# A change to a kernel

A Trainium2 kernel in Tile. Each change is traced through the code before it is run; then its result is given, and at the end why.

## The kernel

This version passes the check below. Parts that the changes do not touch are left out, as marked.

~~~python
from contextlib import ExitStack
import concourse.bass as bass
import concourse.tile as tile
from concourse import mybir
from concourse.masks import make_identity
from concourse._compat import with_exitstack
F32 = mybir.dt.float32
AF = mybir.ActivationFunctionType
ALU = mybir.AluOpType
AX = mybir.AxisListType
PSUM = bass.MemoryType.PSUM
DRAM = bass.MemoryType.DRAM
GROUPS = 32
GN_EPS = 1e-5
DECAY = 0.6
GAIN = 0.4
LN0_EPS = 1e-5
LN1_EPS = 1e-6
def rsqrt_eps(nc, pool, out, var, eps, neg_half, tag):
    rows, n = out.shape
    t = pool.tile([rows, n], F32, tag=tag, name=tag)
    nc.vector.tensor_scalar(t, var, eps, None, ALU.add)
    nc.gpsimd.tensor_tensor(out, t, neg_half[:rows, :n], ALU.pow)
def norm_steps(nc, pool, psum, tag, st, avg, count, neg_half):
# ... lines 25 to 27 left out
    rb = pool.tile([n, 2], F32, tag="gn_rb", name="gn_rb")
    t = {}
    def bank():
        return psum.tile([128, 512], F32, tag=tag, name="gn_ps")
    def means():
        ms = pool.tile([rows, n], F32, tag="gn_ms", name="gn_ms")
        nc.vector.tensor_reduce(ms, sv[:, :, :, 1], AX.X, ALU.add)
        t["ps"] = ps = bank()
        nc.tensor.matmul(ps[:, :n], avg, ms, start=True, stop=True)
        nc.tensor.matmul(ps[:n, n : n + 1], ms, avg[:, 0:1], start=True, stop=True)
    def squares():
        gm = pool.tile([rows, n], F32, tag="gn_gm", name="gn_gm")
        nc.vector.tensor_scalar(gm, t["ps"][:rows, :n], 1.0 / sub, None, ALU.mult)
        t["mean"] = mean = pool.tile([n, 1], F32, tag="gn_mean", name="gn_mean")
        nc.vector.tensor_scalar(mean, t["ps"][:n, n : n + 1], -1.0 / sub, None, ALU.mult)
        d = pool.tile([rows, n, sub], F32, tag="gn_d", name="gn_d", bufs=1)
# ... lines 44 to 50 left out
        ds = pool.tile([rows, n], F32, tag="gn_ds", name="gn_ds")
# ... lines 52 to 54 left out
    def powers():
        ve = pool.tile([n, 1], F32, tag="gn_ve", name="gn_ve")
        nc.vector.tensor_scalar(ve, t["ps"][:n, 0:1], 1.0 / sub, GN_EPS, ALU.mult, ALU.add)
        nc.gpsimd.tensor_tensor(rb[:, 0:1], ve, neg_half[:n, 0:1], ALU.pow)
    def shift():
        nc.vector.tensor_tensor(rb[:, 1:2], t["mean"], rb[:, 0:1], ALU.mult)
    return [means, squares, powers, shift], rb
@with_exitstack
def conv_blocks_kernel(
# ... lines 64 to 79 left out
    w1: bass.AP,
    b1: bass.AP,
    gamma: bass.AP,
    out: bass.AP,
):
    nc = tc.nc
    B, S, _, D = x.shape
    C = W_in.shape[1]
    EXP = w0.shape[1]
    assert x.shape[2] == S and D == 2 * S and C % 128 == 0 and EXP % 128 == 0
    NC = C // 128
    NE = EXP // 128
    GB = min(4, B)
    NG = B // GB
    L = 2 * S - 1
    GS = D // GROUPS
    const = ctx.enter_context(tc.tile_pool(name="const", bufs=1))
    dram = ctx.enter_context(tc.tile_pool(name="dram", bufs=1, space=DRAM))
    P_d = dram.tile([C, B, S, S], F32, name="P_d")
    M_d = dram.tile([S, C, B, S], F32, name="M_d")
    BP = B // 2
    PH = 3
    WV = S // PH
    X1_d = dram.tile([BP * S * PH + 1, D, WV, 2], F32, name="X1_d")
    NV = 2
    WQ = WV // NV
    Y_d = dram.tile([S * PH, BP, NV, D, 2 * WQ], F32, name="Y_d")
    Z0_d = dram.tile([C, 4 * 64 + 2], F32, name="Z0_d")
    HB = 21
    ZO = PH * (HB - 4)
    ZS = ZO + PH * 7
    ZW = 2 * ZS + 64
    Z1_d = dram.tile([D, PH, ZW + 64], F32, name="Z1_d")
    Z2_d = dram.tile([D, 64, ZW], F32, name="Z2_d")
    ident = const.tile([128, 128], F32, name="ident")
    make_identity(nc, ident)
    avg = const.tile([S, 128], F32, name="avg")
    nc.vector.memset(avg, 1.0 / S)
    neg_half = const.tile([128, 64], F32, name="neg_half")
    nc.vector.memset(neg_half, -0.5)
    ones = const.tile([64, 128], F32, name="ones")
    nc.vector.memset(ones, 1.0)
    with (
        tc.tile_pool(name="zprep", bufs=1) as zp,
        tc.tile_pool(name="zpsum", bufs=1, space=PSUM) as zps,
    ):
        k0 = zp.tile([128, NC, 3, 3], F32, name="k0")
        nc.sync.dma_start(
            k0.rearrange("p m a b -> p m (a b)"),
            conv_w.rearrange("(m p) o a b -> p m (o a b)", p=128),
        )
        z0 = zp.tile([128, NC, 4 * 64 + 2], F32, name="z0")
# ... lines 132 to 138 left out
        k1 = zp.tile([49, D], F32, name="k1")
        nc.sync.dma_start(k1, dw_kernel.rearrange("a b o c -> (a b) (o c)"))
        kps = zps.tile([128, 512], F32, name="kps")
        k1t = zp.tile([S, 2, 7, 7], F32, name="k1t")
# ... lines 143 to 146 left out
        z1 = zp.tile([S, 2, PH, ZW + 64], F32, name="z1")
# ... lines 148 to 169 left out
        pad = zp.tile([S, D * WV * 2 // S], F32, name="pad")
# ... lines 171 to 174 left out
    WA = 8
    DH = D - 128
# ... lines 177 to 182 left out
    with ExitStack() as ph:
        cp = ph.enter_context(tc.tile_pool(name="a_const", bufs=1))
        xp = ph.enter_context(tc.tile_pool(name="a_x", bufs=2))
        sp = ph.enter_context(tc.tile_pool(name="a_small", bufs=2))
        tp = ph.enter_context(tc.tile_pool(name="a_t", bufs=2))
        op = ph.enter_context(tc.tile_pool(name="a_out", bufs=3))
        ps_t = ph.enter_context(tc.tile_pool(name="a_ps_t", bufs=2, space=PSUM))
        ps_m = ph.enter_context(tc.tile_pool(name="a_ps_m", bufs=2 * NC, space=PSUM))
        win = cp.tile([128, 3, C], F32, name="win")
        for p, k, c in spans:
            nc.scalar.dma_start(win[p, k], W_in[c])
        bin_ = cp.tile([128, NC], F32, name="bin_")
        with nc.allow_non_contiguous_dma(reason="one bias per partition"):
            nc.scalar.dma_start(bin_, b_in.rearrange("(m p) -> p m", p=128))
        member = cp.tile([GROUPS, 2, GROUPS, GS], F32, name="member")
# ... lines 198 to 203 left out
        NL = 6
        NS = 3
        def load_a(t, b, q):
            w = slice(q * S // NL, (q + 1) * S // NL)
            nc.sync.dma_start(t[:, w, :], x[b, :, w, :])
        def stats_a(ximg):
            st = sp.tile([S, GROUPS, NS, 6], F32, tag="gn_st", name="gn_st")
            n = S // NS
            def step(i, g):
                nc.vector.bn_stats(
                    st[:, g, i], ximg[:, i * n : (i + 1) * n, g * GS : (g + 1) * GS]
                )
            last, rb = norm_steps(nc, sp, ps_t, "pt", st, avg, n * GS // 2, neg_half)
            cols = sp.tile([128, 3, 2], F32, tag="cols", name="cols")
            held = []
            def spread():
                ps = ps_t.tile([128, 512], F32, tag="pt", name="ps_col")
                for k, lo in enumerate((0, 128, DH)):
                    nc.tensor.matmul(
                        ps[:, 2 * k : 2 * k + 2],
                        memberf[:, lo : lo + 128],
                        rb,
                        start=True,
                        stop=True,
                    )
                held.append(ps)
            def keep():
                nc.vector.tensor_copy(cols.rearrange("p k a -> p (k a)"), held[0][:, 0:6])
            bn = [lambda i=i, g=g: step(i, g) for i in range(NS) for g in range(GROUPS)]
            return bn, last + [spread, keep], cols
        def turn(ximg, cols, t, xT, k):
            xw = ximg[:, t * WA : (t + 1) * WA].rearrange("p (j i) c -> p j (i c)", i=2)
            pt = ps_t.tile([128, WA // 2, S], F32, tag="pt", name="pt")
            for j in range(WA // 2):
                nc.tensor.transpose(
                    pt[:, j], xw[:, j, k * 128 : (k + 1) * 128], ident[:S, :S]
                )
            sc, bi = cols[:, k, 0:1], cols[:, k, 1:2]
            if k == 1:
                nc.vector.tensor_scalar(xT[:, k], pt, sc, bi, ALU.mult, ALU.add)
            else:
                nc.scalar.activation(xT[:, k], pt, AF.Identity, bias=bi, scale=sc)
        def project_full(xT):
            pms = {}
            for m in range(NC):
                for q in range(2):
                    pms[m, q] = ps_m.tile([128, WA // 2, S], F32, tag="pm", name="pm")
# ... lines 251 to 257 left out
            return pms
        def project_rest(xT, pms, po):
            for m in range(NC):
                for q in range(2):
# ... lines 262 to 280 left out
        def image(b):
            images[b] = t = xp.tile([S, S, D], F32, tag="ximg", name=f"ximg_{b}")
            return t
        with tc.manual_schedule():
# ... lines 285 to 290 left out
            xT = tp.tile([128, 3, WA // 2, S], F32, tag="xT", name="xT")
            for k in range(3):
                turn(ximg, cols, 0, xT, k)
            for b in range(B):
# ... lines 295 to 298 left out
                for t in range(n_t):
                    if more and t < NL:
                        load_a(nxt, b + 1, t)
                    def ahead(n):
                        if more and t >= 3:
                            for _ in range(n):
                                if bn:
                                    bn.pop(0)()
                    def end(n):
                        if more and t >= n_t - 2:
                            for _ in range(n):
                                last.pop(0)()
                    cur = xT
                    to = (ximg, cols, t + 1) if t + 1 < n_t else (nxt, nxt_cols, 0)
                    if t + 1 < n_t or more:
                        xT = tp.tile([128, 3, WA // 2, S], F32, tag="xT", name="xT")
# ... lines 315 to 317 left out
                    po = op.tile([128, NC, WA, S], F32, tag="po", name="po")
# ... lines 319 to 339 left out
    CC = 4
    HW = S // 2
    SQ = 1.0 - DECAY * DECAY
    KAPPA = 1.0 / (0.25 * GAIN * SQ)
    with ExitStack() as ph:
        cp = ph.enter_context(tc.tile_pool(name="b_const", bufs=1))
        ip = ph.enter_context(tc.tile_pool(name="b_in", bufs=3))
        wp = ph.enter_context(tc.tile_pool(name="b_work", bufs=3))
        op = ph.enter_context(tc.tile_pool(name="b_out", bufs=3))
        ps_c = ph.enter_context(tc.tile_pool(name="b_ps_c", bufs=1, space=PSUM))
        ps_l = ph.enter_context(tc.tile_pool(name="b_ps_l", bufs=4, space=PSUM))
        ps_a = ph.enter_context(tc.tile_pool(name="b_ps_a", bufs=2, space=PSUM))
        decay = ps_c.tile([128, B, S], F32, name="decay")
# ... lines 353 to 355 left out
        mix = cp.tile([128, 128], F32, name="mix")
        with tc.tile_pool(name="b_prep", bufs=1) as pp:
            dec = pp.tile([S, S], F32, name="dec")
            nc.vector.memset(dec, DECAY)
            nc.vector.memset(dec[:, 0:1], 0.0)
            up = pp.tile([S, S], F32, name="up")
            down = pp.tile([S, S], F32, name="down")
# ... lines 363 to 379 left out
        def load_b(i):
            c0 = i * CC
            band = ip.tile([128, CC, 3, 64], F32, tag="band", name=f"band0_{i}")
            pin = ip.tile([128, CC, B, S], F32, tag="pin", name=f"pin_{i}")
# ... lines 384 to 402 left out
        def conv_b(band, pin, c):
            loc = wp.tile([128, NG, GB * S], F32, tag="loc", name="loc")
            pls = [ps_l.tile([128, GB, S], F32, tag="pl", name="pl") for _ in range(2)]
# ... lines 406 to 424 left out
        def mix_b(loc, mo, c):
            for q in range(NG):
                pa = ps_a.tile([128, GB * S], F32, tag="pa", name="pa")
                nc.tensor.matmul(pa, mix, loc[:, q], start=True, stop=True)
                nc.scalar.copy(mo[:, c, q], pa)
        def scan_down(loc):
            z = wp.tile([128, NG, GB * S], F32, tag="z", name="z", bufs=4)
            zf = z.rearrange("p q n -> p (q n)")
            nc.vector.tensor_tensor_scan(
                zf, decay_f, loc.rearrange("p q n -> p (q n)"), 0.0, ALU.mult, ALU.add
            )
            ends = zf.rearrange("p (b h) -> p b h", h=S)[:, :, S - 1]
            nc.gpsimd.tensor_scalar(ends, ends, 1.0 / SQ, None, ALU.mult)
            return z
        def scan_up(z):
            zf = z.rearrange("p q n -> p (q n)")[:, ::-1]
            nc.vector.tensor_tensor_scan(zf, decay_f, zf, 0.0, ALU.mult, ALU.add)
        with tc.manual_schedule():
            loads = {0: load_b(0), 1: load_b(1)}
            locs, zs, mos = {}, {}, {}
            for n in range(C + 2):
                if n < C:
                    i, c = divmod(n, CC)
                    if c == 0:
# ... lines 449 to 451 left out
                        mos[i] = op.tile([128, CC, NG, GB * S], F32, tag="mo", name=f"mo_{i}")
# ... lines 453 to 472 left out
    WB = 2
    NH = PH
    WC = S // NH
    s1_pool = ExitStack()
    s1 = s1_pool.enter_context(tc.tile_pool(name="s1", bufs=1)).tile(
        [128, 2, 2, BP, GROUPS], F32, name="s1"
    )
    with ExitStack() as ph:
        cp = ph.enter_context(tc.tile_pool(name="c_const", bufs=1))
        xp = ph.enter_context(tc.tile_pool(name="c_x", bufs=2))
        ip = ph.enter_context(tc.tile_pool(name="c_in", bufs=4))
        sp = ph.enter_context(tc.tile_pool(name="c_small", bufs=2))
        ps_s = ph.enter_context(tc.tile_pool(name="c_ps_s", bufs=1, space=PSUM))
        ps_t = ph.enter_context(tc.tile_pool(name="c_ps_t", bufs=3, space=PSUM))
        ps_o = ph.enter_context(tc.tile_pool(name="c_ps_o", bufs=4, space=PSUM))
        wc = cp.tile([128, NC, D + 1], F32, name="wc")
        nc.vector.memset(wc, 1.0 / C)
        cst = cp.tile([S, D], F32, name="cst")
        with tc.tile_pool(name="c_prep", bufs=1) as pp:
            wo = pp.tile([128, NC, D], F32, name="wo")
            nc.sync.dma_start(wo, W_out.rearrange("(m p) d -> p m d", p=128))
            gb = pp.tile([128, 2, NC], F32, name="gb")
# ... lines 495 to 497 left out
            bo = pp.tile([S, D], F32, name="bo")
            nc.sync.dma_start(bo, b_out.partition_broadcast(S))
            mean_w = pp.tile([128, 128], F32, name="mean_w")
            nc.vector.memset(mean_w, 1.0 / C)
            lnb = pp.tile([128, NC, S], F32, name="lnb")
            ps = ps_s.tile([128, 512], F32, tag="gn_ps", name="ps_w")
# ... lines 504 to 517 left out
        def load_c(u):
# ... lines 519 to 522 left out
            mt = ip.tile([128, NC, WB, 2, S], F32, tag="mt", name="mt")
            for m in range(NC):
                nc.sync.dma_start(
                    mt[:, m].rearrange("c w b h -> c w (b h)"),
                    M_d[S - we : S - w : PH, m * 128 : (m + 1) * 128, b, :].rearrange(
                        "w c b h -> c w (b h)"
                    ),
                )
            xr = ip.tile([S, 2, WB, D], F32, tag="xr", name="xr", bufs=5)
            for i in range(2):
                nc.sync.dma_start(xr[:, i], x[2 * bp + i, :, w:we:PH, :])
            return mt, xr
        def block_c(mt, po, var, j, b):
            pt = ps_t.tile([128, C], F32, tag="pt", name="pt")
            lhs = [mt[:, m, WB - 1 - j, b, :] for m in range(NC)]
            for m in range(NC):
                nc.tensor.transpose(pt[:S, m * 128 : (m + 1) * 128], lhs[m], ident)
            for m in range(NC):
                nc.tensor.matmul(
                    po[:S, b], lhs[m], wc[:, m], start=(m == 0), stop=(m == NC - 1)
                )
            mean = sp.tile([S, 1], F32, tag="mean", name="mean", bufs=4)
            nc.scalar.copy(mean, po[:S, b, D:])
            sq = sp.tile([S, C], F32, tag="sq", name="sq", bufs=1)
            k = 2 * j + b
            nc.scalar.activation(
                sq, pt[:S], AF.Square, bias=mean, scale=-1.0, accum_out=var[:, k : k + 1]
            )
        def scale_c(var):
            ve = sp.tile([S, 2 * WB], F32, tag="ve", name="ve")
            nc.vector.tensor_scalar(ve, var, 1.0 / C, LN0_EPS * KAPPA**2, ALU.mult, ALU.add)
            rs = sp.tile([S, 2 * WB], F32, tag="rs", name="rs")
            nc.gpsimd.tensor_tensor(rs, ve, neg_half[:S, : 2 * WB], ALU.pow)
            return rs
        def finish_c(x1c, w, pos, rs, xr):
            for j in range(WB):
                for b in range(2):
                    k = 2 * j + b
                    nc.vector.scalar_tensor_tensor(
                        x1c[:, :, w + j, b],
                        pos[j][:S, b, :D],
                        rs[:, k : k + 1],
                        xr[:, b, j],
                        ALU.mult,
                        ALU.add,
                    )
        def group_steps(x1c, k, i):
            bp, part = divmod(k, NH)
            n = part * NS + i
            if n == 0:
                gn[0] = sp.tile([S, 2 * GROUPS, NH * NS, 6], F32, tag="gn_st", name="gn_st", bufs=1)
            st = gn[0]
            w = slice(i * WC // NS, (i + 1) * WC // NS)
            def step(b, g):
                nc.vector.bn_stats(
                    st[:, b * GROUPS + g, n], x1c[:, g * GS : (g + 1) * GS, w, b]
                )
            bn = [lambda b=b, g=g: step(b, g) for g in range(GROUPS) for b in range(2)]
            per = -(-len(bn) // (n_s - 1))
            steps = [bn[j : j + per] for j in range(0, len(bn), per)]
            if n < NH * NS - 1:
                return steps
            last, rb = norm_steps(nc, sp, ps_s, "gn_ps", st, avg, GS * WC // NS // 2, neg_half)
            held = []
            def spread():
                dg = sp.tile([2 * GROUPS, 2, 2 * GROUPS], F32, tag="gn_dg", name="gn_dg", bufs=1)
                for a in range(2):
                    nc.vector.tensor_scalar(
                        dg[:, a],
                        ident[: 2 * GROUPS, : 2 * GROUPS],
                        rb[:, a : a + 1],
                        None,
                        ALU.mult,
                    )
                ps = ps_s.tile([128, 512], F32, tag="gn_ps", name="ps_s1")
                nc.tensor.matmul(
                    ps[:, : 4 * GROUPS],
                    ones[: 2 * GROUPS],
                    dg.rearrange("p a g -> p (a g)"),
                    start=True,
                    stop=True,
                )
                held.append(ps)
            def keep():
                nc.vector.tensor_copy(
                    s1[:, :, :, bp],
                    held[0][:, : 4 * GROUPS].rearrange("p (a b g) -> p a b g", a=2, b=2),
                )
            return steps + [[step] for step in last + [spread, keep]]
        def store_c(x1c, k, q):
            c = slice(q * D // NX, (q + 1) * D // NX)
            bp, p = divmod(k, NH)
            r = bp * S * PH
            nc.sync.dma_start(X1_d[r + p : r + S * PH : PH, c], x1c[:, c])
        NS = 2
        NX = 16
        n_c = WC // WB
        n_s = n_c // NS
        n_u = BP * NH * n_c
        gn = [None]
        ahead = [load_c(0), load_c(1), load_c(2)]
        held = x1c = None
        steps, stores = [], []
        with tc.manual_schedule():
            for u in range(n_u + 1):
                if u + 3 < n_u:
                    ahead.append(load_c(u + 3))
                if stores:
                    stores.pop(0)()
                if held is not None:
                    rs = scale_c(held[1])
                if u < n_u:
                    mt, xr = ahead.pop(0)
                    nc.gpsimd.tensor_tensor(
                        xr.rearrange("p b w c -> p (b w) c"),
                        xr.rearrange("p b w c -> p (b w) c"),
                        cst.unsqueeze(1).to_broadcast([S, 2 * WB, D]),
                        ALU.add,
                    )
                    var = sp.tile([S, 2 * WB], F32, tag="var", name="var")
                    pos = [ps_o.tile([128, 2, D + 1], F32, tag="po", name="po") for _ in range(WB)]
                    for j in range(WB):
                        for b in range(2):
                            block_c(mt, pos[j], var, j, b)
                if steps:
                    for step in steps.pop(0):
                        step()
                if held is not None:
                    k, t = divmod(u - 1, n_c)
                    if t == 0:
                        x1c = xp.tile([S, D, WC, 2], F32, tag="x1c", name="x1c")
                    finish_c(x1c, t * WB, held[0], rs, held[2])
                    if (t + 1) % n_s == 0:
                        steps += group_steps(x1c, k, (t + 1) // n_s - 1)
                    if t == n_c - 1:
                        stores = [lambda q=q, x=x1c, k=k: store_c(x, k, q) for q in range(NX)]
                held = (pos, var, xr) if u < n_u else None
            for store in stores:
                store()
            for step in sum(steps, []):
                step()
    HG = HB - 6
    HC = GS
    CD = 2 * HC
    NB = (S - HB) // HG + 1
    NT = NB // 2
    KB = HB * PH
    assert (NB - 1) * HG + HB == S and NT == 3
    with ExitStack() as ph:
        cp = ph.enter_context(tc.tile_pool(name="d_const", bufs=1))
        ip = ph.enter_context(tc.tile_pool(name="d_in", bufs=5))
        op = ph.enter_context(tc.tile_pool(name="d_out", bufs=2))
        ps_y = ph.enter_context(tc.tile_pool(name="d_ps", bufs=4, space=PSUM))
        dwb = cp.tile([128, D // CD, HC], F32, name="dwb")
        for k in range(2):
            nc.scalar.dma_start(
                dwb[k * 64 : (k + 1) * 64],
                dw_bias.rearrange("(i k c) -> k i c", k=2, c=HC)[k].partition_broadcast(64),
            )
        def load_d(m):
            c = m * HC
            row = D * WV * 2
            xin = ip.tile([128, NT, BP, HC, 2 * WV], F32, tag="xin", name="xin")
            for t in range(NT):
# ... lines 687 to 695 left out
            band = ip.tile([128, HC, ZW], F32, tag="band", name="band1")
# ... lines 697 to 701 left out
        def scale_d(m, xin):
            xv = xin.rearrange("q t a c (v b) -> q t a c v b", b=2)
            for b in range(B):
                sc, sh = (s1[:, a, b % 2, b // 2, m : m + 1] for a in range(2))
                xw = xv[:, :, b // 2, :, :, b % 2]
                nc.vector.tensor_scalar(xw, xw, sc, sh, ALU.mult, ALU.add)
        def conv_d(pair, c, yo, i):
            pys = [
                [ps_y.tile([128, 2, BP, 2 * WV], F32, tag=f"py{a}", name=f"py{a}")
# ... lines 711 to 737 left out
        def store_d(yo, i):
            for bl in range(NB):
# ... lines 740 to 744 left out
                for k in range(2):
                    c = i * CD + k * HC
                    for lo, hi in pieces:
                        r = (S - HB - bl * HG) * PH
                        nc.gpsimd.dma_start(
                            Y_d[r + lo * PH : r + hi * PH, :, :, c : c + HC].rearrange(
                                "r b a c n -> r (b a) (c n)"
                            ),
# ... lines 753 to 757 left out
        with tc.manual_schedule():
# ... lines 759 to 761 left out
            for i in range(n_i):
# ... lines 763 to 769 left out
                yo = op.tile([128, NB, BP * NV, HC, 2 * WQ], F32, tag="yo", name=f"yo_{i}")
# ... lines 771 to 774 left out
    WH = 4
    WE = 2 * WH
    with ExitStack() as ph:
        cp = ph.enter_context(tc.tile_pool(name="e_const", bufs=1))
        ip = ph.enter_context(tc.tile_pool(name="e_in", bufs=2))
        sp = ph.enter_context(tc.tile_pool(name="e_small", bufs=3))
        tp = ph.enter_context(tc.tile_pool(name="e_t", bufs=2))
        ps_t = ph.enter_context(tc.tile_pool(name="e_ps_t", bufs=1, space=PSUM))
        ps_h = ph.enter_context(tc.tile_pool(name="e_ps_h", bufs=4, space=PSUM))
        ps_o = ph.enter_context(tc.tile_pool(name="e_ps_o", bufs=3, space=PSUM))
        w0w = cp.tile([128, 3, EXP], F32, name="w0w")
        w1g = cp.tile([128, NE, D], F32, name="w1g")
        b0g = cp.tile([128, NE], F32, name="b0g")
        b1g = cp.tile([128, 2], F32, name="b1g")
        with tc.tile_pool(name="e_prep", bufs=1) as pp:
            gb = pp.tile([128, 3, 2], F32, name="gb1")
            b0s = pp.tile([128, NE], F32, name="b0s")
            b1s = pp.tile([128, 2, 2], F32, name="b1s")
            with nc.allow_non_contiguous_dma(reason="one value per partition"):
                for p, k, c in spans:
                    nc.sync.dma_start(w0w[p, k], w0[c])
                    nc.sync.dma_start(gb[p, k, 0:1], ln_gamma[c].unsqueeze(1))
                    nc.sync.dma_start(gb[p, k, 1:2], ln_beta[c].unsqueeze(1))
                nc.sync.dma_start(b0s, b0.rearrange("(m p) -> p m", p=128))
                for a, v in enumerate((b1, gamma)):
                    nc.sync.dma_start(b1s[:, 0, a : a + 1], v[:128].unsqueeze(1))
                    for i in range(2):
                        nc.sync.dma_start(
                            b1s[i * DH : (i + 1) * DH, 1, a : a + 1], v[128:].unsqueeze(1)
                        )
            nc.sync.dma_start(w1g, w1.rearrange("(m p) d -> p m d", p=128))
            gm = pp.tile([128, D], F32, name="gm")
            nc.sync.dma_start(gm, gamma.partition_broadcast(128))
            nc.vector.tensor_tensor(b1g, b1s[:, :, 0], b1s[:, :, 1], ALU.mult)
            for m in range(NE):
                nc.vector.tensor_tensor(w1g[:, m], w1g[:, m], gm, ALU.mult)
            ps = ps_t.tile([128, 512], F32, tag="pt", name="ps_b0")
            for m in range(NE):
                for p, k, _ in spans[:2]:
                    nc.tensor.matmul(
                        ps[:, m : m + 1],
                        w0w[p, k, m * 128 : (m + 1) * 128],
# ... lines 817 to 819 left out
                    )
            nc.vector.tensor_tensor(b0g, b0s, ps[:, :NE], ALU.add)
            for k in range(3):
                nc.vector.tensor_scalar(
                    w0w[:, k], w0w[:, k], gb[:, k, 0:1], None, ALU.mult
                )
        def place(n):
            bp, n = divmod(n, PH * NV)
            return (bp, *divmod(n, NV))
        def load_e(n):
            bp, p, a = place(n)
            y = ip.tile([S, D, 2 * WQ], F32, tag="y", name=f"y_{n}")
            nc.sync.dma_start(y, Y_d[PH - 1 - p :: PH, bp, a])
            r = ip.tile([S, D, 2 * WQ], F32, tag="r", name=f"r_{n}")
            row = bp * S * PH
            nc.sync.dma_start(
                r,
                X1_d[row + p : row + S * PH : PH, :, a * WQ : (a + 1) * WQ, :].rearrange(
                    "h c v b -> h c (v b)"
                ),
            )
            return y, r
        n_y = BP * PH * NV
        per = WQ // WH
        n_u = n_y * per
        ins, mvs, rss, yns, yTs, outs = {}, {}, {}, {}, {}, {}
        def stats_e(u, j):
            n, t = divmod(u, per)
            if j == 0:
                if t == 0 and n == 0:
                    ins[0] = load_e(0)
                if t == 1 and n + 1 < n_y:
                    ins[n + 1] = load_e(n + 1)
                mvs[u] = sp.tile([S, WE, 2], F32, tag="mv", name="mv")
            st = sp.tile([S, 6], F32, tag="st", name="st", bufs=4)
            nc.vector.bn_stats(st, ins[n][0][:, :, t * WE + j])
            nc.vector.bn_aggr(mvs[u][:, j], st)
            if j == WE - 1:
                rss[u] = sp.tile([S, WE], F32, tag="rs", name="rs")
                rsqrt_eps(nc, sp, rss[u], mvs[u][:, :, 1], LN1_EPS, neg_half, "rs_ve")
        def norm_e(u, j):
            n, t = divmod(u, per)
            if j == 0:
                yns[u] = sp.tile([S, WE, D], F32, tag="yn", name="yn", bufs=2)
            nc.vector.tensor_scalar(
                yns[u][:, j],
                ins[n][0][:, :, t * WE + j],
                mvs[u][:, j, 0:1],
                rss[u][:, j : j + 1],
                ALU.subtract,
                ALU.mult,
            )
        def turn_in(u, k):
            if k == 0:
                yTs[u] = tp.tile([128, 3, WH, S], F32, tag="yT", name="yT")
            yp = yns[u].rearrange("p (j i) c -> p j (i c)", i=2)
            pt = ps_t.tile([128, WH, S], F32, tag="pt", name="pt")
            for j in range(WH):
                nc.tensor.transpose(
                    pt[:, j], yp[:, j, k * 128 : (k + 1) * 128], ident[:S, :S]
                )
            nc.vector.tensor_copy(yTs[u][:, k], pt[:, :, ::-1])
        def turn_out(u, j):
            of, ot_, xo = outs[u]
            n, t = divmod(u, per)
            r = ins[n][1][:, :, t * WE + 2 * j : t * WE + 2 * j + 2].rearrange("p c w -> p w c")
            pt = ps_t.tile([128, 3, 128], F32, tag="pt", name="pt")
            for k, src in enumerate((of[:, 0, j], of[:, 1, j], ot_[:, j])):
                nc.tensor.transpose(pt[:S, k], src, ident)
            o = xo[:, :, j]
            nc.vector.tensor_tensor(
                o[:, :, :128], pt[:S, 0:2], r[:, :, :128], ALU.add
            )
            nc.vector.tensor_tensor(
                o[:, :, 128:],
                pt[:S, 2].rearrange("p (i c) -> p i c", i=2),
                r[:, :, 128:],
                ALU.add,
            )
            if j == WH - 1:
                bp, p, a = place(n)
                w = (a * WQ + t * WH) * PH + p
                we = w + (WH - 1) * PH + 1
                for b in range(2):
                    nc.gpsimd.dma_start(out[2 * bp + b, :, w:we:PH, :], xo[:, b])
                del outs[u]
                if t == per - 1:
                    del ins[n]
        def first_layer(u, g, mb):
            yT = yTs[u].rearrange("p k j h -> p k (j h)")
            ms = (2 * mb, 2 * mb + 1)
            hps = {}
            for m in ms:
                for q in range(2):
                    hps[m, q] = ps_h.tile([128, WH * S], F32, tag="hp", name="hp")
                    nc.tensor.matmul(
                        hps[m, q],
                        w0w[:, 2 * q, m * 128 : (m + 1) * 128],
                        yT[:, 2 * q],
                        start=True,
                        stop=False,
                    )
            for m in ms:
                for q in range(2):
                    p = slice(q * DH, (q + 1) * DH)
                    nc.tensor.matmul(
                        hps[m, q],
                        w0w[p, 1, m * 128 : (m + 1) * 128],
                        yT[p, 1],
                        start=False,
                        stop=True,
                    )
            for m in ms:
                for q in range(2):
                    nc.scalar.activation(
                        g[:, m, q], hps[m, q], AF.Gelu, bias=b0g[:, m : m + 1], scale=1.0
                    )
        def second_layer_full(g, of, q):
            po = ps_o.tile([128, WH * S], F32, tag="po", name="po")
            for m in range(NE):
                nc.tensor.matmul(
                    po, w1g[:, m, :128], g[:, m, q], start=(m == 0), stop=(m == NE - 1)
                )
            nc.scalar.activation(
                of[:, q].rearrange("p j h -> p (j h)"),
                po,
                AF.Identity,
                bias=b1g[:, 0:1],
                scale=1.0,
            )
        def second_layer_rest(g, po, ms):
            for m in ms:
                for q in range(2):
                    nc.tensor.matmul(
                        po[q * DH : (q + 1) * DH],
                        w1g[:, m, 128:],
                        g[:, m, q],
                        start=(m == 0),
                        stop=(m == NE - 1),
                    )
        for j in range(WE):
            stats_e(0, j)
        for j in range(WE):
            norm_e(0, j)
        for k in range(3):
            turn_in(0, k)
        for j in range(WE):
            stats_e(1, j)
        for j in range(WE):
            norm_e(1, j)
        for u in range(n_u + 1):
            cur, nxt = u < n_u, u + 1 < n_u
            if cur:
                g = tp.tile([128, NE, 2, WH * S], F32, tag="g", name="g", bufs=1)
                of = tp.tile([128, 2, WH, S], F32, tag="of", name="of")
                ot_ = tp.tile([128, WH, S], F32, tag="ot", name="ot")
                xo = tp.tile([S, 2, WH, D], F32, tag="xo", name="xo")
            def ahead(i):
                if u + 2 < n_u:
                    if i < 4:
                        stats_e(u + 2, 2 * i)
                        stats_e(u + 2, 2 * i + 1)
                    else:
                        norm_e(u + 2, 2 * i - 8)
                        norm_e(u + 2, 2 * i - 7)
            for k in range(3):
                if cur:
                    first_layer(u, g, k)
                if nxt:
                    turn_in(u + 1, k)
                ahead(k)
            if nxt:
                del yns[u + 1]
            if u >= 1:
                turn_out(u - 1, 0)
            ahead(3)
            if cur:
                second_layer_full(g, of, 0)
            if u >= 1:
                turn_out(u - 1, 1)
            ahead(4)
            ahead(5)
            if cur:
                second_layer_full(g, of, 1)
            if u >= 1:
                turn_out(u - 1, 2)
            ahead(6)
            ahead(7)
            if cur:
                po = ps_o.tile([128, WH * S], F32, tag="po", name="po")
                second_layer_rest(g, po, range(NE))
                nc.scalar.activation(
                    ot_.rearrange("p j h -> p (j h)"),
                    po,
                    AF.Identity,
                    bias=b1g[:, 1:2],
                    scale=1.0,
                )
                outs[u] = (of, ot_, xo)
            if u >= 1:
                turn_out(u - 1, 3)
_INS = [
# ... lines 1022 to 1039 left out
def kernel(**inputs):
# ... lines 1041 to 1047 left out
    for name in _INS:
        a = _np.ascontiguousarray(inputs[name])
        arrays[f"in_{name}_dram"] = a
        args.append(
            nc.dram_tensor(
# ... lines 1053 to 1056 left out
    args.append(nc.dram_tensor("out_0_dram", shape, F32, kind="ExternalOutput").ap())
# ... lines 1058 to 1062 left out
~~~

## The check

Each version is built for the chip and then run in the instruction-level simulator with its race detector on. The run must end, and the outputs must be finite and agree with the reference within bounds. A version can fail by a data race, a semaphore race, a deadlock, NaN or inf, wrong values, a read of memory that it has not written, or a refusal by the build. The simulator fills memory that was never written with NaN and refuses most reads of bytes that still belong to an earlier tile. Tile gives a tile its slot at its first write; tiles of one tag take their slots in the order in which the code first writes them, while other ready work may be reordered; a deadlock over slots is found when the kernel is built. The race detector takes semaphore waits and drains, with what follows from them, as order. Queue order serves between TensorE's matmuls and transposes, except in the row-tile case below; on another engine it does not order a compute instruction's write after an earlier compute instruction's read, whatever the distance. It also counts as data races, when nothing orders them, two engines on one PSUM bank and 32-partition quadrant, reads included; two matmuls from different row tiles of one tiling mode into one bank and quadrant; and two Pool instructions in which different Q7 cores both read or both write the same 16 partitions, the cores being counted from each operand's start partition. A wait on an engine's compute instruction covers its earlier compute instructions. Most reads of SBUF or PSUM bytes last written under another tensor's name are refused, padding included.

## Change 1, to the kernel above

~~~diff
--- before.py
+++ after.py
@@ -101,6 +101,7 @@
     PH = 3
     WV = S // PH
     X1_d = dram.tile([BP * S * PH + 1, D, WV, 2], F32, name="X1_d")
+    X2_d = dram.tile([BP, PH, S, WV, 2, D], F32, name="X2_d")
     NV = 2
     WQ = WV // NV
     Y_d = dram.tile([S * PH, BP, NV, D, 2 * WQ], F32, name="Y_d")
@@ -554,18 +555,27 @@
             rs = sp.tile([S, 2 * WB], F32, tag="rs", name="rs")
             nc.gpsimd.tensor_tensor(rs, ve, neg_half[:S, : 2 * WB], ALU.pow)
             return rs
-        def finish_c(x1c, w, pos, rs, xr):
+        def finish_c(x1c, k, w, pos, rs, xr):
+            x1u = sp.tile([S, WB, 2, D], F32, tag="x1u", name="x1u", bufs=3)
             for j in range(WB):
                 for b in range(2):
                     k = 2 * j + b
                     nc.vector.scalar_tensor_tensor(
-                        x1c[:, :, w + j, b],
+                        x1u[:, j, b],
                         pos[j][:S, b, :D],
                         rs[:, k : k + 1],
                         xr[:, b, j],
                         ALU.mult,
                         ALU.add,
                     )
+            nc.gpsimd.dma_start(
+                X2_d[k // NH, k % NH, :, w : w + WB].rearrange("h v b c -> h (v b c)"),
+                x1u.rearrange("h v b c -> h (v b c)"),
+            )
+            nc.vector.tensor_copy(
+                x1c[:, :, w : w + WB].rearrange("h c v b -> h (v b) c"),
+                x1u.rearrange("h v b c -> h (v b) c"),
+            )
         def group_steps(x1c, k, i):
             bp, part = divmod(k, NH)
             n = part * NS + i
@@ -651,7 +661,7 @@
                     k, t = divmod(u - 1, n_c)
                     if t == 0:
                         x1c = xp.tile([S, D, WC, 2], F32, tag="x1c", name="x1c")
-                    finish_c(x1c, t * WB, held[0], rs, held[2])
+                    finish_c(x1c, k, t * WB, held[0], rs, held[2])
                     if (t + 1) % n_s == 0:
                         steps += group_steps(x1c, k, (t + 1) // n_s - 1)
                     if t == n_c - 1:
@@ -774,38 +784,33 @@
     s1_pool.close()
     WH = 4
     WE = 2 * WH
+    HE = 128 // WH
     with ExitStack() as ph:
         cp = ph.enter_context(tc.tile_pool(name="e_const", bufs=1))
         ip = ph.enter_context(tc.tile_pool(name="e_in", bufs=2))
         sp = ph.enter_context(tc.tile_pool(name="e_small", bufs=3))
         tp = ph.enter_context(tc.tile_pool(name="e_t", bufs=2))
-        ps_t = ph.enter_context(tc.tile_pool(name="e_ps_t", bufs=1, space=PSUM))
+        ps_t = ph.enter_context(tc.tile_pool(name="e_ps_t", bufs=2, space=PSUM))
         ps_h = ph.enter_context(tc.tile_pool(name="e_ps_h", bufs=4, space=PSUM))
-        ps_o = ph.enter_context(tc.tile_pool(name="e_ps_o", bufs=3, space=PSUM))
+        ps_o = ph.enter_context(tc.tile_pool(name="e_ps_o", bufs=2, space=PSUM))
         w0w = cp.tile([128, 3, EXP], F32, name="w0w")
         w1g = cp.tile([128, NE, D], F32, name="w1g")
         b0g = cp.tile([128, NE], F32, name="b0g")
-        b1g = cp.tile([128, 2], F32, name="b1g")
+        b1g = cp.tile([128, D], F32, name="b1g")
         with tc.tile_pool(name="e_prep", bufs=1) as pp:
             gb = pp.tile([128, 3, 2], F32, name="gb1")
             b0s = pp.tile([128, NE], F32, name="b0s")
-            b1s = pp.tile([128, 2, 2], F32, name="b1s")
             with nc.allow_non_contiguous_dma(reason="one value per partition"):
                 for p, k, c in spans:
                     nc.sync.dma_start(w0w[p, k], w0[c])
                     nc.sync.dma_start(gb[p, k, 0:1], ln_gamma[c].unsqueeze(1))
                     nc.sync.dma_start(gb[p, k, 1:2], ln_beta[c].unsqueeze(1))
                 nc.sync.dma_start(b0s, b0.rearrange("(m p) -> p m", p=128))
-                for a, v in enumerate((b1, gamma)):
-                    nc.sync.dma_start(b1s[:, 0, a : a + 1], v[:128].unsqueeze(1))
-                    for i in range(2):
-                        nc.sync.dma_start(
-                            b1s[i * DH : (i + 1) * DH, 1, a : a + 1], v[128:].unsqueeze(1)
-                        )
             nc.sync.dma_start(w1g, w1.rearrange("(m p) d -> p m d", p=128))
             gm = pp.tile([128, D], F32, name="gm")
             nc.sync.dma_start(gm, gamma.partition_broadcast(128))
-            nc.vector.tensor_tensor(b1g, b1s[:, :, 0], b1s[:, :, 1], ALU.mult)
+            nc.sync.dma_start(b1g, b1.partition_broadcast(128))
+            nc.vector.tensor_tensor(b1g, b1g, gm, ALU.mult)
             for m in range(NE):
                 nc.vector.tensor_tensor(w1g[:, m], w1g[:, m], gm, ALU.mult)
             ps = ps_t.tile([128, 512], F32, tag="pt", name="ps_b0")
@@ -826,33 +831,39 @@
         def place(n):
             bp, n = divmod(n, PH * NV)
             return (bp, *divmod(n, NV))
-        def load_e(n):
+        per = WQ // WH
+        n_y = BP * PH * NV
+        n_u = n_y * per
+        ys, rs_, mvs, rss, yns, yTs, gs, xos = {}, {}, {}, {}, {}, {}, {}, {}
+        def load_y(n):
             bp, p, a = place(n)
-            y = ip.tile([S, D, 2 * WQ], F32, tag="y", name=f"y_{n}")
-            nc.sync.dma_start(y, Y_d[PH - 1 - p :: PH, bp, a])
-            r = ip.tile([S, D, 2 * WQ], F32, tag="r", name=f"r_{n}")
-            row = bp * S * PH
-            nc.sync.dma_start(
-                r,
-                X1_d[row + p : row + S * PH : PH, :, a * WQ : (a + 1) * WQ, :].rearrange(
-                    "h c v b -> h c (v b)"
-                ),
-            )
-            return y, r
-        n_y = BP * PH * NV
-        per = WQ // WH
-        n_u = n_y * per
-        ins, mvs, rss, yns, yTs, outs = {}, {}, {}, {}, {}, {}
+            ys[n] = ip.tile([S, D, 2 * WQ], F32, tag="y", name=f"y_{n}")
+            nc.sync.dma_start(ys[n], Y_d[PH - 1 - p :: PH, bp, a])
+        def load_r(u):
+            n, t = divmod(u, per)
+            bp, p, a = place(n)
+            v = a * WQ + t * WH
+            rs_[u] = ip.tile([128, S // HE, 2 * D], F32, tag="r", name="r", bufs=4)
+            for k in range(S // HE):
+                nc.sync.dma_start(
+                    rs_[u][:, k],
+                    X2_d[bp, p, k * HE : (k + 1) * HE, v : v + WH].rearrange(
+                        "h v b c -> h v (b c)"
+                    ),
+                )
+        def bias_r(u):
+            r = rs_[u].rearrange("p k (b c) -> p (k b) c", b=2)
+            nc.gpsimd.tensor_tensor(
+                r, r, b1g.unsqueeze(1).to_broadcast([128, 2 * S // HE, D]), ALU.add
+            )
         def stats_e(u, j):
             n, t = divmod(u, per)
             if j == 0:
-                if t == 0 and n == 0:
-                    ins[0] = load_e(0)
-                if t == 1 and n + 1 < n_y:
-                    ins[n + 1] = load_e(n + 1)
+                if t == 0 and n + 1 < n_y:
+                    load_y(n + 1)
                 mvs[u] = sp.tile([S, WE, 2], F32, tag="mv", name="mv")
             st = sp.tile([S, 6], F32, tag="st", name="st", bufs=4)
-            nc.vector.bn_stats(st, ins[n][0][:, :, t * WE + j])
+            nc.vector.bn_stats(st, ys[n][:, :, t * WE + j])
             nc.vector.bn_aggr(mvs[u][:, j], st)
             if j == WE - 1:
                 rss[u] = sp.tile([S, WE], F32, tag="rs", name="rs")
@@ -863,7 +874,7 @@
                 yns[u] = sp.tile([S, WE, D], F32, tag="yn", name="yn", bufs=2)
             nc.vector.tensor_scalar(
                 yns[u][:, j],
-                ins[n][0][:, :, t * WE + j],
+                ys[n][:, :, t * WE + j],
                 mvs[u][:, j, 0:1],
                 rss[u][:, j : j + 1],
                 ALU.subtract,
@@ -871,42 +882,20 @@
             )
         def turn_in(u, k):
             if k == 0:
-                yTs[u] = tp.tile([128, 3, WH, S], F32, tag="yT", name="yT")
+                yTs[u] = tp.tile([128, 3, S, WH], F32, tag="yT", name="yT")
             yp = yns[u].rearrange("p (j i) c -> p j (i c)", i=2)
             pt = ps_t.tile([128, WH, S], F32, tag="pt", name="pt")
             for j in range(WH):
                 nc.tensor.transpose(
                     pt[:, j], yp[:, j, k * 128 : (k + 1) * 128], ident[:S, :S]
                 )
-            nc.vector.tensor_copy(yTs[u][:, k], pt[:, :, ::-1])
-        def turn_out(u, j):
-            of, ot_, xo = outs[u]
-            n, t = divmod(u, per)
-            r = ins[n][1][:, :, t * WE + 2 * j : t * WE + 2 * j + 2].rearrange("p c w -> p w c")
-            pt = ps_t.tile([128, 3, 128], F32, tag="pt", name="pt")
-            for k, src in enumerate((of[:, 0, j], of[:, 1, j], ot_[:, j])):
-                nc.tensor.transpose(pt[:S, k], src, ident)
-            o = xo[:, :, j]
-            nc.vector.tensor_tensor(
-                o[:, :, :128], pt[:S, 0:2], r[:, :, :128], ALU.add
-            )
-            nc.vector.tensor_tensor(
-                o[:, :, 128:],
-                pt[:S, 2].rearrange("p (i c) -> p i c", i=2),
-                r[:, :, 128:],
-                ALU.add,
-            )
-            if j == WH - 1:
-                bp, p, a = place(n)
-                w = (a * WQ + t * WH) * PH + p
-                we = w + (WH - 1) * PH + 1
-                for b in range(2):
-                    nc.gpsimd.dma_start(out[2 * bp + b, :, w:we:PH, :], xo[:, b])
-                del outs[u]
-                if t == per - 1:
-                    del ins[n]
-        def first_layer(u, g, mb):
-            yT = yTs[u].rearrange("p k j h -> p k (j h)")
+            nc.vector.tensor_copy(
+                yTs[u][:, k].rearrange("p h j -> p j h"), pt[:, :, ::-1]
+            )
+        def first_layer(u, mb):
+            if mb == 0:
+                gs[u] = tp.tile([128, NE, 2, WH * S], F32, tag="g", name="g")
+            yT, g = yTs[u].rearrange("p k h j -> p k (h j)"), gs[u]
             ms = (2 * mb, 2 * mb + 1)
             hps = {}
             for m in ms:
@@ -934,90 +923,66 @@
                     nc.scalar.activation(
                         g[:, m, q], hps[m, q], AF.Gelu, bias=b0g[:, m : m + 1], scale=1.0
                     )
-        def second_layer_full(g, of, q):
-            po = ps_o.tile([128, WH * S], F32, tag="po", name="po")
-            for m in range(NE):
-                nc.tensor.matmul(
-                    po, w1g[:, m, :128], g[:, m, q], start=(m == 0), stop=(m == NE - 1)
-                )
-            nc.scalar.activation(
-                of[:, q].rearrange("p j h -> p (j h)"),
-                po,
-                AF.Identity,
-                bias=b1g[:, 0:1],
-                scale=1.0,
-            )
-        def second_layer_rest(g, po, ms):
-            for m in ms:
-                for q in range(2):
+        def second_layer(u, k):
+            if k == 0:
+                xos[u] = tp.tile([128, S // HE, 2, D], F32, tag="xo", name="xo")
+            g, xo = gs[u], xos[u]
+            po = ps_o.tile([128, 2, D], F32, tag="po", name="po")
+            for q in range(2):
+                for m in range(NE):
                     nc.tensor.matmul(
-                        po[q * DH : (q + 1) * DH],
-                        w1g[:, m, 128:],
-                        g[:, m, q],
+                        po[:, q],
+                        g[:, m, q, k * 128 : (k + 1) * 128],
+                        w1g[:, m],
                         start=(m == 0),
                         stop=(m == NE - 1),
                     )
-        for j in range(WE):
-            stats_e(0, j)
-        for j in range(WE):
-            norm_e(0, j)
-        for k in range(3):
-            turn_in(0, k)
-        for j in range(WE):
-            stats_e(1, j)
-        for j in range(WE):
-            norm_e(1, j)
-        for u in range(n_u + 1):
-            cur, nxt = u < n_u, u + 1 < n_u
-            if cur:
-                g = tp.tile([128, NE, 2, WH * S], F32, tag="g", name="g", bufs=1)
-                of = tp.tile([128, 2, WH, S], F32, tag="of", name="of")
-                ot_ = tp.tile([128, WH, S], F32, tag="ot", name="ot")
-                xo = tp.tile([S, 2, WH, D], F32, tag="xo", name="xo")
-            def ahead(i):
-                if u + 2 < n_u:
-                    if i < 4:
-                        stats_e(u + 2, 2 * i)
-                        stats_e(u + 2, 2 * i + 1)
-                    else:
-                        norm_e(u + 2, 2 * i - 8)
-                        norm_e(u + 2, 2 * i - 7)
-            for k in range(3):
-                if cur:
-                    first_layer(u, g, k)
-                if nxt:
-                    turn_in(u + 1, k)
-                ahead(k)
-            if nxt:
-                del yns[u + 1]
-            if u >= 1:
-                turn_out(u - 1, 0)
-            ahead(3)
-            if cur:
-                second_layer_full(g, of, 0)
-            if u >= 1:
-                turn_out(u - 1, 1)
-            ahead(4)
-            ahead(5)
-            if cur:
-                second_layer_full(g, of, 1)
-            if u >= 1:
-                turn_out(u - 1, 2)
-            ahead(6)
-            ahead(7)
-            if cur:
-                po = ps_o.tile([128, WH * S], F32, tag="po", name="po")
-                second_layer_rest(g, po, range(NE))
-                nc.scalar.activation(
-                    ot_.rearrange("p j h -> p (j h)"),
-                    po,
-                    AF.Identity,
-                    bias=b1g[:, 1:2],
-                    scale=1.0,
-                )
-                outs[u] = (of, ot_, xo)
-            if u >= 1:
-                turn_out(u - 1, 3)
+            nc.vector.tensor_tensor(
+                xo[:, k].rearrange("p b c -> p (b c)"),
+                po.rearrange("p b c -> p (b c)"),
+                rs_[u][:, k],
+                ALU.add,
+            )
+            n, t = divmod(u, per)
+            bp, p, a = place(n)
+            w = (a * WQ + t * WH) * PH + p
+            we = w + (WH - 1) * PH + 1
+            for b in range(2):
+                nc.gpsimd.dma_start(
+                    out[2 * bp + b, k * HE : (k + 1) * HE, w:we:PH, :], xo[:, k, b]
+                )
+        assert S // HE == 3
+        with tc.manual_schedule():
+            load_y(0)
+            load_r(0)
+            for u in range(2):
+                for j in range(WE):
+                    stats_e(u, j)
+                for j in range(WE):
+                    norm_e(u, j)
+                if u == 0:
+                    for k in range(3):
+                        turn_in(0, k)
+            for u in range(n_u + 1):
+                for k in range(3):
+                    if u < n_u:
+                        first_layer(u, k)
+                    if u + 1 < n_u:
+                        turn_in(u + 1, k)
+                    if k == 0:
+                        if u + 1 < n_u:
+                            load_r(u + 1)
+                        if u < n_u:
+                            bias_r(u)
+                    if u + 2 < n_u:
+                        if k < 2:
+                            for j in range(4 * k, 4 * k + 4):
+                                stats_e(u + 2, j)
+                        else:
+                            for j in range(WE):
+                                norm_e(u + 2, j)
+                    if u >= 1:
+                        second_layer(u - 1, k)
 _INS = [
     "x",
     "L0_conv_W_in",
~~~

### Trace

1. The diff, hunk by hunk.
 - A DRAM tile `X2_d` [BP, PH, S, WV, 2, D] is added.
 - `finish_c` gains a parameter `k` and a tile `x1u` (tag x1u, bufs=3). Vector writes `x1u`, a Pool-queue DMA stores it to `X2_d[k // NH, k % NH, :, w : w + WB]`, and Vector copies it to `x1c`.
 - The call passes the caller's `k`.
 - Phase E: `HE = 128 // WH`; `ps_t` goes from 1 to 2 buffers and `ps_o` from 3 to 2; `b1g` becomes [128, D], and `b1s` goes.
 - `load_e` splits into `load_y` (Y_d) and `load_r` (X2_d, tag r, bufs=4); `bias_r` adds `b1g` on Pool.
 - `yT` becomes [128, 3, S, WH]; `turn_out` goes; `second_layer` makes the output with `g` stationary, adds `r` and stores.
 - The main loop is rewritten under `manual_schedule`.

2. Sizes. `HB = 21`, `HG = 15`, and the assert `(NB - 1) * HG + HB == S` with `NT == 3` gives NB 6 or 7. NT = NB // 2, so S is 96 or 111; `S // HE == 3` with HE = 32 and S divisible by 3 and 32-row blocks fits S = 96. Then D = 192, WV = 32, WQ = 16, per = 4, NH = PH = 3, n_c = 16. `for k in range(3): first_layer(u, k)` uses m up to 5, so NE = 6. B is not printed; BP = B // 2.

3. PSUM in phase E. `pt` is 4*96*4 = 1536 B, one bank each; `hp` is 384*4 = 1536 B; `po` is 2*192*4 = 1536 B. That makes 2 + 4 + 2 = 8 banks, which fits. In `po` the q=0 group runs m = 0..5 to its stop, and only then does q=1 issue `start`. That start clears the bits of the bank but not the data, as the Trainium skill's PSUM page states, and q=0 issues nothing after it. The sums survive.

4. SBUF. `x1u` is 2*2*192*4 = 3072 B, times 3 gives 9216 B beside two 49152 B `x1c` tiles. In phase E, y takes 2*24576, r 4*4608, g 2*18432, yn 2*6144, yT and xo 2*4608 each, weights about 14.6 KB; roughly 150 KB. No tight total appears.

5. Do the phase E slots form a cycle? At trip u, `load_r(u + 1)` is written while r of u-1 and u is live: three of four slots. `g` of u is first written at k=0 of trip u; its slot belonged to g of u-2, last read by `second_layer(u - 2, 2)` in trip u-1. `yns[u + 2]` begins at k=2, after `turn_in(u + 1, 2)`, and takes the slot of `yns[u]`, finished one trip earlier. `load_y(n + 1)` comes at t=0 of n; y_{n-1} was last read by `norm_e` of the preceding unit, already issued. At the last trip, u = n_u, only `second_layer(u - 1, k)` runs. The order written has no wait on later work.

6. Layout of the new second layer. `yT` puts columns as (h j), so columns k*128..k*128+127 of `g` are h = 32k..32k+31 with j = 0..3. Output partition is h*4 + v. `load_r` reads `X2_d[bp, p, k*HE:(k+1)*HE, v:v+WH]` in h, v order, and the store to `out` takes h then w. These agree. The source is [32, 4, 384] against a destination [128, 384]; the element counts match at 49152. How the builder treats the differing shapes is not shown, so the verdict does not rest on it.

7. Operands. `second_layer` on Vector has one PSUM input (`po`) and one SBUF input (`rs_[u][:, k]`), legal. `bias_r` runs on Pool over SBUF only. `b1g` is filled by `b1.partition_broadcast(128)` and multiplied by `gm` before use; Tile orders these through the tiles. `w0w`, `yT` and row tiles in `first_layer` keep their partition ranges.

8. Who writes `X2_d`, and where? The signature is `def finish_c(x1c, k, w, pos, rs, xr):`, and the body of the loops holds `k = 2 * j + b`. That assigns the same local name as the parameter. With WB = 2 the values are:
 - j=0, b=0: k = 0
 - j=0, b=1: k = 1
 - j=1, b=0: k = 2
 - j=1, b=1: k = 3

 The DMA follows the loops, so `k // NH` = 3 // 3 = 1 and `k % NH` = 0. The passed value is gone.

9. Trips of phase C by hand. At u = 1 the caller has k = 0, t = 0 and passes w = 0; the store goes to `X2_d[1, 0, :, 0:2]`, where [0, 0] was meant. At u = 17 the caller has k = 1, t = 0; the store again goes to `X2_d[1, 0, :, 0:2]`. At u = n_u the caller has k = BP*3 - 1, t = 15, w = 30; the store goes to `X2_d[1, 0, :, 30:32]`. Every store lands in block [1, 0]. The caller's own `k` is a separate local in the outer function, so `group_steps` and `store_c` still get the right one.

10. Could another line fill the other blocks? `X2_d` appears only in its declaration, in `finish_c` and in `load_r`, among the printed lines. The left-out parts belong to functions that the diff leaves alone, and the name is new with the diff, so no unseen line can write it. `X1_d` gets its own data through `store_c`, but that is another tensor.

11. The first read. `load_r(0)`: u = 0 gives n = 0, t = 0, `place(0)` = (0, 0, 0), v = 0. It reads `X2_d[0, 0, 0:32, 0:4]`, bytes that nothing has written. No schedule can supply them, because no instruction writes block [0, 0]. If BP were 1, index 1 on the first dimension would itself be out of bounds; with BP of 2 or more the unwritten read stands.

12. Are there ordering hazards in the new stores? The repeated writes to [1, 0] are write after write on one DRAM tile, which Tile orders by its access history. `x1u` is read by DMA and by Vector before its slot returns after three uses, also tracked. Neither outranks step 11.

13. Weighing. The shadowed `k` is certain on every schedule: all but one (bp, p) block of `X2_d` is never written, and the first residual load reads one of the unwritten ones. If that read were let through, the NaN fill would pass through `bias_r` and `second_layer` into `out`; the unwritten read comes before that. The only competing risk is the builder objecting to the DMA shapes of step 6, which the printed lines do not settle. The forecast is a failure by reading memory that was never written.

Verdict before the run: it reads memory that it has not written, or goes out of bounds (chance of passing: 3 in 100).

### Result

The version produced NaN or inf.

~~~text
NonfiniteError: X2_d_63 has 49152 nan elements, 100%
~~~

## Trying a fix

Steps 8 to 11 found it. The message's 49152 elements are the 32 * 4 * 384 values of one `load_r` block, first `X2_d[0, 0, 0:32, 0:4]`; 100% NaN fits never-written bytes. The repair must keep the caller's `k` alive until the store to `X2_d`.

~~~diff
--- before.py
+++ after.py
@@ -560,9 +560,9 @@
             for j in range(WB):
                 for b in range(2):
-                    k = 2 * j + b
+                    e = 2 * j + b
                     nc.vector.scalar_tensor_tensor(
                         x1u[:, j, b],
                         pos[j][:S, b, :D],
-                        rs[:, k : k + 1],
+                        rs[:, e : e + 1],
                         xr[:, b, j],
                         ALU.mult,
~~~

With `e` as the column index, `k // NH` and `k % NH` follow the caller through every pair and part, and w steps 0 to 30, so all blocks that `load_r` reads are written once. No tile, count or space total changes. The remaining risk is a fault in phase E that the NaN hid, such as the [32, 4, 384] block against 128 partitions or the order of the output stores; the layouts agree on paper. Chance of passing: 88 in 100.

The patched version passed the check.

The run confirms that with the local index renamed `e`, the caller's `k` reaches the `X2_d` store, and phase E then meets the check. It was not run on a chip. The patch cures the fault and gives up no overlap and no part of the change. Renaming the parameter and its two uses in the store would mend it equally well. The other hunks passed only together, so none is proven alone.

## Why change 1 failed

The deciding rule is Python's: an assignment in a Python function rebinds a parameter of the same name. Before the change `finish_c` had no parameter `k`; its local `k` served only as the column of `rs`, and nothing after the loops read it. A chip's output would be wrong too (not run): the code itself adds unwritten residuals into `out`, and the [1, 0] block holds only the last writer's data.

The trace in hindsight. The forecast named the right fault, an unwritten read; the result files it under NaN or inf, because the unwritten bytes hold the NaN fill. Steps 8, 9 and 11 decided it, and they hold. One clause of step 10 is false: left-out lines such as 817 to 819 sit in `conv_blocks_kernel`, which the diff edits. The step's conclusion still holds, because those lines are unchanged and the name `X2_d` is new. The count in the message confirms step 2's D = 192, and with D = 2 * S gives S = 96; step 2 had fixed S loosely, as 111 // 32 is also 3. Step 6 left open whether the builder takes a [32, 4, 384] source against a [128, 384] destination. The patched version leaves those lines alone and passes, so that is settled.

To carry over. When a change adds a parameter to an existing function, check whether the body assigns that name, in a loop or outside one, before a use that needs the passed value. Then work out which blocks of the new DRAM tile the stores really reach before the first load.
